# Reordered set-up of the Mamba and windowed-attention phases: first layer norm issued ahead of the constants, and the zeroing of the query tiles split over two engines

A Trainium2 kernel in raw Bass, reviewed for correctness before it was run.

## The reference

~~~python
import numpy as np
import jax
import jax.numpy as jnp
def _softmax(x, axis=-1):
    return jax.nn.softmax(x, axis=axis)
def _gelu(x):
    return jax.nn.gelu(x, approximate=True)
def _silu(x):
    return jax.nn.silu(x)
def _sigmoid(x):
    return jax.nn.sigmoid(x)
def _layernorm(x, axis=-1, eps=1e-05):
    m = jnp.mean(x, axis=axis, keepdims=True)
    v = jnp.var(x, axis=axis, keepdims=True)
    return (x - m) / jnp.sqrt(v + eps)
def _scatter_add(tgt, idx, src, axis=0):
    return tgt.at[idx].add(src)
def _segment_sum(src, seg, n):
    return jax.ops.segment_sum(src, seg, n)
kernel_name = 'mk_macaron_d2_jaxref_r8_2c658b'
def setup_inputs(seed: int=0):
    np.random.seed(seed)
    _w = jnp.asarray
    def _L0_attn_setup():
        import jax, jax.numpy as jnp
        import numpy as np
        B_SZ, L, D_MODEL = (2, 256, 128)
        EXPAND, D_STATE, D_CONV = (2, 16, 4)
        D_INNER = EXPAND * D_MODEL
        DT_RANK = D_MODEL // 16
        def _layernorm(x, g, b, eps=1e-05):
            mu = x.mean(-1, keepdims=True)
            var = ((x - mu) ** 2).mean(-1, keepdims=True)
            return (x - mu) * jax.lax.rsqrt(var + eps) * g + b
        def _causal_dwconv(x, w, b):
            xt = x.transpose(0, 2, 1)
            k = w[:, None, :]
            y = jax.lax.conv_general_dilated(xt, k, window_strides=(1,), padding=[(D_CONV - 1, 0)], dimension_numbers=('NCH', 'OIH', 'NCH'), feature_group_count=D_INNER)
            return (y + b[None, :, None]).transpose(0, 2, 1)
        def _selective_scan(u, dt, A, Bm, C, D):
            def step(h, inp):
                u_t, dt_t, B_t, C_t = inp
                dA = jnp.exp(dt_t[..., None] * A)
                h = dA * h + (dt_t * u_t)[..., None] * B_t[:, None, :]
                y = jnp.einsum('bdn,bn->bd', h, C_t)
                return (h, y)
            h0 = jnp.zeros((u.shape[0], A.shape[0], A.shape[1]), u.dtype)
            xs = (u.transpose(1, 0, 2), dt.transpose(1, 0, 2), Bm.transpose(1, 0, 2), C.transpose(1, 0, 2))
            _, ys = jax.lax.scan(step, h0, xs)
            return ys.transpose(1, 0, 2) + u * D
        def _mamba_layer(x, p):
            xz = x @ p['in_proj_w']
            xi, z = jnp.split(xz, 2, axis=-1)
            xi = jax.nn.silu(_causal_dwconv(xi, p['conv_w'], p['conv_b']))
            xdb = xi @ p['x_proj_w']
            dt = xdb[..., :DT_RANK]
            Bm = xdb[..., DT_RANK:DT_RANK + D_STATE]
            C = xdb[..., DT_RANK + D_STATE:]
            dt = jax.nn.softplus(dt @ p['dt_proj_w'] + p['dt_proj_b'])
            A = -jnp.exp(p['A_log'])
            y = _selective_scan(xi, dt, A, Bm, C, p['D'])
            return y * jax.nn.silu(z) @ p['out_proj_w']
        key = jax.random.key(seed)
        ks = jax.random.split(key, 14)
        s = 0.02
        inp = {'x': jax.random.normal(ks[0], (B_SZ, L, D_MODEL), jnp.float32), 'ln_gamma': jnp.ones((D_MODEL,), jnp.float32), 'ln_beta': jnp.zeros((D_MODEL,), jnp.float32), 'in_proj_w': jax.random.normal(ks[1], (D_MODEL, 2 * D_INNER), jnp.float32) * s, 'conv_w': jax.random.normal(ks[2], (D_INNER, D_CONV), jnp.float32) * 0.2, 'conv_b': jnp.zeros((D_INNER,), jnp.float32), 'x_proj_w': jax.random.normal(ks[3], (D_INNER, DT_RANK + 2 * D_STATE), jnp.float32) * s, 'dt_proj_w': jax.random.normal(ks[4], (DT_RANK, D_INNER), jnp.float32) * DT_RANK ** (-0.5), 'dt_proj_b': jnp.log(jnp.expm1(jax.random.uniform(ks[5], (D_INNER,), jnp.float32, 0.001, 0.1))), 'A_log': jnp.log(jnp.broadcast_to(jnp.arange(1, D_STATE + 1, dtype=jnp.float32), (D_INNER, D_STATE))), 'D': jnp.ones((D_INNER,), jnp.float32), 'out_proj_w': jax.random.normal(ks[6], (D_INNER, D_MODEL), jnp.float32) * s, 'glu_w': jax.random.normal(ks[7], (D_MODEL, 2 * D_MODEL), jnp.float32) * s, 'glu_b': jnp.zeros((2 * D_MODEL,), jnp.float32)}
        return inp
    _L0_attn_in = _L0_attn_setup()
    def _L0_ffn_setup():
        import jax, jax.numpy as jnp
        import numpy as np
        B, S, D, E, K = (2, 256, 128, 8, 2)
        H = 4 * D
        key = jax.random.key(seed)
        ks = jax.random.split(key, 6)
        x = jax.random.normal(ks[0], (B, S, D), dtype=jnp.float32)
        lim_g = np.sqrt(6.0 / (D + E)).astype(np.float32)
        W_gate = jax.random.uniform(ks[1], (D, E), minval=-lim_g, maxval=lim_g, dtype=jnp.float32)
        lim1 = np.sqrt(1.0 / D).astype(np.float32)
        lim2 = np.sqrt(1.0 / H).astype(np.float32)
        W1 = jax.random.uniform(ks[2], (E, D, H), minval=-lim1, maxval=lim1, dtype=jnp.float32)
        b1 = jax.random.uniform(ks[3], (E, H), minval=-lim1, maxval=lim1, dtype=jnp.float32)
        W2 = jax.random.uniform(ks[4], (E, H, D), minval=-lim2, maxval=lim2, dtype=jnp.float32)
        b2 = jax.random.uniform(ks[5], (E, D), minval=-lim2, maxval=lim2, dtype=jnp.float32)
        return {'x': x, 'W_gate': W_gate, 'W1': W1, 'b1': b1, 'W2': W2, 'b2': b2}
    _L0_ffn_in = _L0_ffn_setup()
    def _L1_attn_setup():
        import jax, jax.numpy as jnp
        import numpy as np
        H = 16
        WIN = 64
        key = jax.random.key(seed)
        ks = jax.random.split(key, 4)
        B, S, D = (1, 512, 128)
        s = 1.0 / np.sqrt(D)
        x = jax.random.normal(ks[0], (B, S, D), jnp.float32)
        Wqkv = jax.random.normal(ks[1], (3 * D, D), jnp.float32) * s
        bqkv = jnp.zeros((3 * D,), jnp.float32)
        Wout = jax.random.normal(ks[2], (D, D), jnp.float32) * s
        bout = jnp.zeros((D,), jnp.float32)
        return {'x': x, 'Wqkv': Wqkv, 'bqkv': bqkv, 'Wout': Wout, 'bout': bout}
    _L1_attn_in = _L1_attn_setup()
    def _L1_ffn_setup():
        import jax, jax.numpy as jnp
        import numpy as np
        HIDDEN = 128
        INTER = 512
        N_EXPERTS = 8
        def geglu(x, w1, w2, w3):
            return jax.nn.gelu(x @ w1, approximate=False) * (x @ w2) @ w3
        key = jax.random.key(seed)
        ks = jax.random.split(key, 8)
        s = 0.02
        x = jax.random.normal(ks[0], (2, 256, HIDDEN), dtype=jnp.float32)
        w1s = jax.random.normal(ks[1], (HIDDEN, INTER), dtype=jnp.float32) * s
        w2s = jax.random.normal(ks[2], (HIDDEN, INTER), dtype=jnp.float32) * s
        w3s = jax.random.normal(ks[3], (INTER, HIDDEN), dtype=jnp.float32) * s
        W1 = jax.random.normal(ks[4], (N_EXPERTS, HIDDEN, INTER), dtype=jnp.float32) * s
        W2 = jax.random.normal(ks[5], (N_EXPERTS, HIDDEN, INTER), dtype=jnp.float32) * s
        W3 = jax.random.normal(ks[6], (N_EXPERTS, INTER, HIDDEN), dtype=jnp.float32) * s
        Wg = jax.random.normal(ks[7], (HIDDEN, N_EXPERTS), dtype=jnp.float32) * s
        return {'x': x, 'w1s': w1s, 'w2s': w2s, 'w3s': w3s, 'W1': W1, 'W2': W2, 'W3': W3, 'Wg': Wg}
    _L1_ffn_in = _L1_ffn_setup()
    _d = {'L0_attn_x': _L0_attn_in['x'], 'L0_attn_ln_gamma': _L0_attn_in['ln_gamma'], 'L0_attn_ln_beta': _L0_attn_in['ln_beta'], 'L0_attn_in_proj_w': _L0_attn_in['in_proj_w'], 'L0_attn_conv_w': _L0_attn_in['conv_w'], 'L0_attn_conv_b': _L0_attn_in['conv_b'], 'L0_attn_x_proj_w': _L0_attn_in['x_proj_w'], 'L0_attn_dt_proj_w': _L0_attn_in['dt_proj_w'], 'L0_attn_dt_proj_b': _L0_attn_in['dt_proj_b'], 'L0_attn_A_log': _L0_attn_in['A_log'], 'L0_attn_D': _L0_attn_in['D'], 'L0_attn_out_proj_w': _L0_attn_in['out_proj_w'], 'L0_attn_glu_w': _L0_attn_in['glu_w'], 'L0_attn_glu_b': _L0_attn_in['glu_b'], 'L0_ffn_W_gate': _L0_ffn_in['W_gate'], 'L0_ffn_W1': _L0_ffn_in['W1'], 'L0_ffn_b1': _L0_ffn_in['b1'], 'L0_ffn_W2': _L0_ffn_in['W2'], 'L0_ffn_b2': _L0_ffn_in['b2'], 'L1_attn_Wqkv': _L1_attn_in['Wqkv'], 'L1_attn_bqkv': _L1_attn_in['bqkv'], 'L1_attn_Wout': _L1_attn_in['Wout'], 'L1_attn_bout': _L1_attn_in['bout'], 'L1_ffn_w1s': _L1_ffn_in['w1s'], 'L1_ffn_w2s': _L1_ffn_in['w2s'], 'L1_ffn_w3s': _L1_ffn_in['w3s'], 'L1_ffn_W1': _L1_ffn_in['W1'], 'L1_ffn_W2': _L1_ffn_in['W2'], 'L1_ffn_W3': _L1_ffn_in['W3'], 'L1_ffn_Wg': _L1_ffn_in['Wg']}
    _x0 = _d['L0_attn_x']
    _d['L0_attn_x'] = jax.random.normal(jax.random.fold_in(jax.random.key(seed), 1), (8, 512, 128), dtype=_x0.dtype)
    del _x0
    return _d
def reference(L0_attn_x, L0_attn_ln_gamma, L0_attn_ln_beta, L0_attn_in_proj_w, L0_attn_conv_w, L0_attn_conv_b, L0_attn_x_proj_w, L0_attn_dt_proj_w, L0_attn_dt_proj_b, L0_attn_A_log, L0_attn_D, L0_attn_out_proj_w, L0_attn_glu_w, L0_attn_glu_b, L0_ffn_W_gate, L0_ffn_W1, L0_ffn_b1, L0_ffn_W2, L0_ffn_b2, L1_attn_Wqkv, L1_attn_bqkv, L1_attn_Wout, L1_attn_bout, L1_ffn_w1s, L1_ffn_w2s, L1_ffn_w3s, L1_ffn_W1, L1_ffn_W2, L1_ffn_W3, L1_ffn_Wg):
    def _L0_attn_ref(x, ln_gamma, ln_beta, in_proj_w, conv_w, conv_b, x_proj_w, dt_proj_w, dt_proj_b, A_log, D, out_proj_w, glu_w, glu_b):
        import jax, jax.numpy as jnp
        import numpy as np
        B_SZ, L, D_MODEL = (2, 256, 128)
        EXPAND, D_STATE, D_CONV = (2, 16, 4)
        D_INNER = EXPAND * D_MODEL
        DT_RANK = D_MODEL // 16
        def _layernorm(x, g, b, eps=1e-05):
            mu = x.mean(-1, keepdims=True)
            var = ((x - mu) ** 2).mean(-1, keepdims=True)
            return (x - mu) * jax.lax.rsqrt(var + eps) * g + b
        def _causal_dwconv(x, w, b):
            xt = x.transpose(0, 2, 1)
            k = w[:, None, :]
            y = jax.lax.conv_general_dilated(xt, k, window_strides=(1,), padding=[(D_CONV - 1, 0)], dimension_numbers=('NCH', 'OIH', 'NCH'), feature_group_count=D_INNER)
            return (y + b[None, :, None]).transpose(0, 2, 1)
        def _selective_scan(u, dt, A, Bm, C, D):
            def step(h, inp):
                u_t, dt_t, B_t, C_t = inp
                dA = jnp.exp(dt_t[..., None] * A)
                h = dA * h + (dt_t * u_t)[..., None] * B_t[:, None, :]
                y = jnp.einsum('bdn,bn->bd', h, C_t)
                return (h, y)
            h0 = jnp.zeros((u.shape[0], A.shape[0], A.shape[1]), u.dtype)
            xs = (u.transpose(1, 0, 2), dt.transpose(1, 0, 2), Bm.transpose(1, 0, 2), C.transpose(1, 0, 2))
            _, ys = jax.lax.scan(step, h0, xs)
            return ys.transpose(1, 0, 2) + u * D
        def _mamba_layer(x, p):
            xz = x @ p['in_proj_w']
            xi, z = jnp.split(xz, 2, axis=-1)
            xi = jax.nn.silu(_causal_dwconv(xi, p['conv_w'], p['conv_b']))
            xdb = xi @ p['x_proj_w']
            dt = xdb[..., :DT_RANK]
            Bm = xdb[..., DT_RANK:DT_RANK + D_STATE]
            C = xdb[..., DT_RANK + D_STATE:]
            dt = jax.nn.softplus(dt @ p['dt_proj_w'] + p['dt_proj_b'])
            A = -jnp.exp(p['A_log'])
            y = _selective_scan(xi, dt, A, Bm, C, p['D'])
            return y * jax.nn.silu(z) @ p['out_proj_w']
        p = dict(in_proj_w=in_proj_w, conv_w=conv_w, conv_b=conv_b, x_proj_w=x_proj_w, dt_proj_w=dt_proj_w, dt_proj_b=dt_proj_b, A_log=A_log, D=D, out_proj_w=out_proj_w)
        skip = x
        h = _layernorm(x, ln_gamma, ln_beta)
        h = _mamba_layer(h, p)
        h = jax.nn.gelu(h, approximate=False)
        g = h @ glu_w + glu_b
        h = g[..., :D_MODEL] * jax.nn.sigmoid(g[..., D_MODEL:])
        return h + skip
    def _L0_ffn_ref(x, W_gate, W1, b1, W2, b2):
        import jax, jax.numpy as jnp
        import numpy as np
        B, S, D, E, K = (2, 256, 128, 8, 2)
        H = 4 * D
        gate = jnp.einsum('bsd,de->bse', x, W_gate)
        kth = jax.lax.top_k(gate, K)[0][..., -1:]
        mask = jax.nn.softmax(jnp.where(gate >= kth, gate, -jnp.inf), axis=-1)
        h = jax.nn.relu(jnp.einsum('bsd,edh->bseh', x, W1) + b1)
        y = jnp.einsum('bseh,ehd->bsed', h, W2) + b2
        return (y * mask[..., None]).mean(axis=-2)
    def _L1_attn_ref(x, Wqkv, bqkv, Wout, bout):
        import jax, jax.numpy as jnp
        import numpy as np
        H = 16
        WIN = 64
        B, S, D = x.shape
        d = D // H
        pads = WIN // 2
        C = WIN
        N = S // C
        L = C + WIN - 1
        qkv = (x @ Wqkv.T + bqkv).reshape(B, S, 3, H, d).transpose(2, 0, 3, 1, 4)
        q, k, v = (qkv[0], qkv[1], qkv[2])
        kp = jnp.pad(k, ((0, 0), (0, 0), (pads, pads), (0, 0)))
        vp = jnp.pad(v, ((0, 0), (0, 0), (pads, pads), (0, 0)))
        idx = jnp.arange(N)[:, None] * C + jnp.arange(L)[None, :]
        kb = kp[:, :, idx, :]
        vb = vp[:, :, idx, :]
        qc = q.reshape(B, H, N, C, d)
        scores = jnp.einsum('bhncd,bhnld->bhncl', qc, kb) / np.sqrt(d).astype(np.float32)
        c = jnp.arange(C)[:, None]
        j = jnp.arange(L)[None, :]
        band = (j >= c) & (j < c + WIN)
        scores = jnp.where(band, scores, -jnp.inf)
        attn = jax.nn.softmax(scores, axis=-1)
        o = jnp.einsum('bhncl,bhnld->bhncd', attn, vb).reshape(B, H, S, d)
        o = o.transpose(0, 2, 1, 3).reshape(B, S, D)
        return o @ Wout.T + bout
    def _L1_ffn_ref(x, w1s, w2s, w3s, W1, W2, W3, Wg):
        import jax, jax.numpy as jnp
        import numpy as np
        HIDDEN = 128
        INTER = 512
        N_EXPERTS = 8
        def geglu(x, w1, w2, w3):
            return jax.nn.gelu(x @ w1, approximate=False) * (x @ w2) @ w3
        B, T, C = x.shape
        xf = x.reshape(-1, C)
        shared = geglu(xf, w1s, w2s, w3s)
        logits = xf @ Wg
        idx = jnp.argmax(logits, axis=-1)
        final = jnp.zeros_like(xf)
        for e in range(N_EXPERTS):
            y = geglu(xf, W1[e], W2[e], W3[e])
            final = final + jnp.where((idx == e)[:, None], y, 0.0)
        return (shared + final).reshape(B, T, C)
    x = L0_attn_x
    x = x + 0.5 * _L0_ffn_ref(_layernorm(x, axis=-1), L0_ffn_W_gate, L0_ffn_W1, L0_ffn_b1, L0_ffn_W2, L0_ffn_b2)
    x = x + _L0_attn_ref(_layernorm(x, axis=-1), L0_attn_ln_gamma, L0_attn_ln_beta, L0_attn_in_proj_w, L0_attn_conv_w, L0_attn_conv_b, L0_attn_x_proj_w, L0_attn_dt_proj_w, L0_attn_dt_proj_b, L0_attn_A_log, L0_attn_D, L0_attn_out_proj_w, L0_attn_glu_w, L0_attn_glu_b)
    x = x + 0.5 * _L0_ffn_ref(_layernorm(x, axis=-1), L0_ffn_W_gate, L0_ffn_W1, L0_ffn_b1, L0_ffn_W2, L0_ffn_b2)
    x = x + 0.5 * _L1_ffn_ref(_layernorm(x, axis=-1), L1_ffn_w1s, L1_ffn_w2s, L1_ffn_w3s, L1_ffn_W1, L1_ffn_W2, L1_ffn_W3, L1_ffn_Wg)
    x = x + _L1_attn_ref(_layernorm(x, axis=-1), L1_attn_Wqkv, L1_attn_bqkv, L1_attn_Wout, L1_attn_bout)
    x = x + 0.5 * _L1_ffn_ref(_layernorm(x, axis=-1), L1_ffn_w1s, L1_ffn_w2s, L1_ffn_w3s, L1_ffn_W1, L1_ffn_W2, L1_ffn_W3, L1_ffn_Wg)
    return x
_drawn_inputs = setup_inputs
def setup_inputs(seed=0):
    import zlib
    import numpy as np
    out = dict(_drawn_inputs(seed))
    spreads = {'L0_attn_ln_gamma': (1.0, 0.2),
     'L0_attn_ln_beta': (0.0, 0.1),
     'L0_attn_conv_b': (0.0, 0.1),
     'L0_attn_D': (1.0, 0.2),
     'L0_attn_glu_b': (0.0, 0.1),
     'L1_attn_bqkv': (0.0, 0.1),
     'L1_attn_bout': (0.0, 0.1)}
    factors = {}
    for name, (base, spread) in spreads.items():
        noise = np.random.default_rng([zlib.crc32(name.encode()), seed]).standard_normal(out[name].shape)
        drawn = base * np.exp(spread * noise) if base else spread * noise
        out[name] = jnp.asarray(drawn.astype(out[name].dtype))
    for name, factor in factors.items():
        out[name] = (out[name] * factor).astype(out[name].dtype)
    return out
~~~

## The kernel before

This version passed the check below.

Parts that the change does not touch are left out, as marked.

~~~python
from contextlib import ExitStack
import numpy as np
import concourse.bass as bass
from concourse import mybir
F32 = mybir.dt.float32
F32R = mybir.dt.float32r
ALU = mybir.AluOpType
ACT = mybir.ActivationFunctionType
AX = mybir.AxisListType
NSEQ, SEQ, D = 8, 512, 128
P = 128
NT = SEQ // P
EPS = 1e-5
E = 8
HID = 512
HC = HID // P
INNER, NST, RANK, TAPS = 256, 16, 8, 4
NH = INNER // P
HEADS, WIN = 16, 64
HD = D // HEADS
HG = 4
QB = 32
PAD = WIN // 2
KW = 96
ENGINES = ("pe", "act", "dve", "pool", "sp")
HEADROOM = 1 << 14
class Sems:
    def __init__(self, nc, ctx):
        self.nc, self.ctx = nc, ctx
        self.sem = {e: ctx.enter_context(nc.semaphore("done_" + e)) for e in ENGINES}
        self.at = {e: HEADROOM for e in ENGINES}
        self.started = False
    def dma(self, name, start):
        self.sem[name] = self.ctx.enter_context(self.nc.semaphore("dma_" + name))
        self.at[name] = start
class Steps:
    def __init__(self):
        self.steps = []
    def add(self, engine, name, emit, after=()):
        self.steps.append((engine, name, emit, after.split() if isinstance(after, str) else list(after), False))
    def dma(self, name, emit, after="", engine="sp"):
        self.steps.append((engine, name, emit, after.split(), True))
def run(nc, sems, before=None, loop=None, count=0, after=None):
# ... lines 44 to 67 left out
    new_engines, sems.started = not sems.started, True
    def emit_all(part, n, per, engine, eng, i):
        waited = {}
        for who, name, emit, after_, is_dma in part.steps:
            if who != engine:
                continue
            for a in after_:
# ... lines 75 to 81 left out
                key, value = (s, inside), base[s] + rel
                if waited.get(key, -HEADROOM) >= value:
                    continue
                waited[key] = value
                eng.wait_ge(sems.sem[s], i * per[s] + value if inside else value)
            emit(eng, i).then_inc(sems.sem[name if is_dma else engine], 16 if is_dma else 1)
    def stream(engine):
        def body(eng):
            if new_engines:
# ... lines 91 to 179 left out
def ffn0(nc, sems, C, bank, xin, xout, w, spare=0):
    with ExitStack() as ctx:
        def sb(name, shape, dt=F32):
            return ctx.enter_context(nc.sbuf_tensor(name + w["tag"], shape, dt))
        T = ln_tiles(sb)
# ... lines 185 to 201 left out
        NR = 4
        hf = [sb(f"hf{r}", [P, SEQ]) for r in range(NR)]
        HB, YB = bank[0:4], bank[4:6]
        TB, GB = bank[6], bank[7]
# ... lines 206 to 212 left out
        for e in range(E):
            split_weight(wl, f"w{e}", w["up"](e), raw[e % 4][:], up_hi[:, e, :], up_lo[:, e, :], f"w{e - 4}.lo" if e >= 4 else "")
            wl.dma(f"wd{e}", (lambda e: lambda eng, i: eng.dma_start(dn[:, e, :, :], w["down"](e)))(e))
        def prep(st, par, ahead, q):
            n = f"p{q}" if ahead else f"s{q}"
            last = lambda names: before_first(names) if ahead else ""
# ... lines 219 to 253 left out
        for q in range(2):
# ... lines 255 to 271 left out
            bias.add("dve", f"c{q}.acc", lambda eng, i, q=q: eng.tensor_tensor(acc[q][:], acc[q][:], GB[:].rearrange("p (k d) -> p k d", d=D), ALU.add), f"c{q}.mm a{q}.2")
            def nm(kind, j, dj=0):
                k = j - dj
                return f"{kind}{q}.{k}" if k >= 0 else f"{kind}{1 - q}.{k + len(jobs)}{back}"
# ... lines 276 to 304 left out
            LEAD = 2
# ... lines 306 to 319 left out
def consts(nc, sems, sb):
    C = dict(ident=sb("ident", [P, P]), eps=sb("eps", [P, 1]), one=sb("one", [P, 1]), pow2=sb("pow2", [P, E]))
# ... lines 322 to 342 left out
def mamba(nc, sems, C, bank, xin, xout, a):
    with ExitStack() as ctx:
        def sb(name, shape, dt=F32):
            return ctx.enter_context(nc.sbuf_tensor(name + "_m", shape, dt))
        def two(name, shape, dt=F32):
            return [sb(name + str(p), shape, dt) for p in range(2)]
        T = ln_tiles(sb)
# ... lines 350 to 379 left out
        RA, RP = 8, 4
# ... lines 381 to 388 left out
        SB, SC, SY, SX = bank[0:2], bank[2:4], bank[4:6], bank[6:8]
        GAM, BET, CB, DV, DB, = 0, 1, 2, 4, 6
# ... lines 391 to 425 left out
        def prep(q, start=False):
# ... lines 427 to 451 left out
            def inp(c):
                X = SX[(c + 1) % 2]
                busy = {0: last(f"{prev}.v0{back} go{q}.0"), 1: ""}.get(c) if c < 2 else f" {n}.e{c - 2}"
                st.add("pe", f"{n}.in{c}", lambda eng, i: eng.matmul(X[:], w_in[:, c * P:(c + 1) * P], hT[:], start=True, stop=True), f"{n}.h" + busy)
            def gate_or_inner(c):
                X = SX[(c + 1) % 2]
# ... lines 458 to 523 left out
        def tail(q, end=False):
            tag = "e." if end else ""
            back = "@1" if q == 1 and not end else ""
            half = 1 - q
            other = "" if end or half else "@1"
            out = []
            def put(*steps):
                out.append([(e, tag + n, f, af.split(), d) for e, n, f, af, d in steps])
            prev = lambda name: f"{name}" if end else name + other
            for h in range(NH):
                put(("dve", f"yd{q}.{h}", (lambda h: lambda eng, i: eng.scalar_tensor_tensor(y2[h][:], u[q][:, h, :], cols[:, DV + h:DV + h + 1], SY[h][:], ALU.mult, ALU.add))(h),
                     f"ys{q}.{2 * NST - NH + h}{back} {prev(f'op{1 - q}')}" + ("" if end else " s.mem"), False))
                put(("dve", f"y2{q}.{h}", (lambda h: lambda eng, i: eng.tensor_tensor(y2[h][:], y2[h][:], sz[q][:, h, :], ALU.mult))(h), f"{tag}yd{q}.{h}", False))
            def outp(eng, i):
                for h in range(NH):
                    x = eng.matmul(SX[0][:], w_out[:, h, :], y2[h][:], start=h == 0, stop=h == NH - 1)
                return x
            ready = "p0.v1 p0.v0" if end else before_first(f"p{q ^ 1}.v1" + ("@1" if half == 0 else "") + f" p{q ^ 1}.v0" + ("@1" if half == 0 else ""))
            put(("pe", f"op{q}", outp, f"{tag}y2{q}.0 {tag}y2{q}.1 " + ready, False))
            put(("act", f"gT{q}", lambda eng, i: eng.activation(gT[:], SX[0][:], ACT.Gelu), f"{tag}op{q} " + prev(f"gl{1 - q}"), False))
            glus = (SX[1], SX[0])
            def glu(eng, i):
# ... lines 546 to 548 left out
                    x = eng.matmul(dst, ones[:], b_glu[:], start=False, stop=True)
                return x
            put(("pe", f"gl{q}", glu, f"{tag}gT{q}", False))
            G = [t[:].rearrange("p (k c) -> p k c", k=2) for t in glus]
            put(*[("act", f"sg{q}.{k}", (lambda k: lambda eng, i: eng.activation(sg[:, 2 * k:2 * k + 2, :], G[k][:, :, D:2 * D], ACT.Sigmoid))(k),
                   f"{tag}gl{q} " + prev(f"go{1 - q}.1"), False) for k in range(2)])
            for k in range(2):
                put(("dve", f"go{q}.{k}", (lambda k: lambda eng, i: eng.tensor_tensor(o[q][:, 2 * k:2 * k + 2, :], G[k][:, :, 0:D], sg[:, 2 * k:2 * k + 2, :], ALU.mult))(k),
                     f"{tag}sg{q}.{k} " + (f"st{q}" if end else f"st{q}@1"), False))
            put(("dve", f"fin{q}", lambda eng, i: eng.tensor_tensor(o[q][:], o[q][:], skip[q][:], ALU.add), f"{tag}go{q}.0 {tag}go{q}.1", False))
            row = lambda i: NSEQ if end else i * 2 + (1 - q)
            put(("sp", f"st{q}", lambda eng, i: eng.dma_start(tokens(xout, row(i)), o[q][:]), f"{tag}fin{q}", True))
            return out
        def memory(eng, i):
            for t in (u[1], sz[1], skip[1]):
                x = eng.memset(t[:], 0.0)
            return x
        st.add("pool", "s.mem0", memory)
        st.add("dve", "s.mem", lambda eng, i: [eng.memset(SY[h][:], 0.0) for h in range(NH)][-1], "s.mem0")
        needs = {"s0.h": ["cols"], "s0.in0": ["mw0"], "s0.u0": ["cols"], "s0.e0": ["z3"], "s0.c0.0": ["diag"], "s0.dtr": ["mw1"],
                 "s0.bc": ["mx0", "mx1", "mx2", "mx3"], "s0.dt0": ["mw2"], "s0.T": ["cols"], "s0.v0": ["cols"]}
        st.steps += [(e, nm, f, list(af) + needs.get(nm, []), d) for part in prep(0, True) for e, nm, f, af, d in part]
        loop = Steps()
        once = {"op1": ["mw3"], "gl1": ["mw4", "mw5", "z2"]}
        jobs = [(n, h) for n in range(NST) for h in range(NH)]
        NJ = len(jobs)
        AHEAD = 4
        LEAD = {("bb", 0), ("bb", 1), ("bc", 0)} | {("da", j) for j in range(AHEAD)}
        class Jobs:
            def __init__(self, now, start=False):
                self.now, self.start, self.out = now, start, []
            def ref(self, kind, G, j):
                total = NJ if kind in ("da", "db", "hs", "ph", "ys") else NST
                G, j = G + j // total, j % total
                back = -((G - ((kind, j) in LEAD)) // 2)
                if self.start:
                    return f"s.{kind}{G % 2}.{j}" if G >= 0 else ""
                name = f"{kind}{G % 2}.{j}" + (f"@{back}" if back else "")
                return name + (f" s.{kind}{G % 2}.{j}" if back and G == 0 and (kind, j) in LEAD else "")
            def ready(self, G):
                if self.start:
                    return "s0.du1 s0.spl1 s0.spl0"
                back = "@1" if G == 0 else ""
                return before_first(" ".join(f"p{G % 2}.{k}{back}" for k in ("du1", "spl1", "spl0")))
            def add(self, engine, kind, G, j, emit, after):
                self.out.append([(engine, ("s." if self.start else "") + f"{kind}{G % 2}.{j}", emit, after.split(), False)])
            def bcast_b(self, G, n):
                G, n = G + n // NST, n % NST
# ... lines 597 to 607 left out
            def times_b(self, G, j):
                G, j = G + j // NJ, j % NJ
                n, h = jobs[j]
                B = in_b(j)
                self.add("dve", "db", G, j, lambda eng, i: eng.tensor_tensor(B[:], du[G % 2][:, h, :], SB[n % 2][:], ALU.mult), self.ref("bb", G, n))
            def scan(self, G, j):
                B = in_b(j)
# ... lines 615 to 620 left out
            def ysum(self, G, j):
                n, h = jobs[j]
                y_free = "" if n else f"yd{1 - G % 2}.{h}"
                self.add("pe", "ys", G, j, lambda eng, i: eng.matmul(SY[h][:], C["ident"][:], ph[j % RP][:], start=n == 0, stop=n == NST - 1, skip_group_check=True),
                         self.ref("ph", G, j) + " " + y_free)
        assert NJ % RA == 0 and NJ % RP == 0 and NJ % 4 == 0
        in_b = lambda j: db[j % 4]
        lead = Jobs(0, start=True)
# ... lines 629 to 632 left out
        lead.bcast_c(0, 0)
        st.steps += [(e, nm, f, list(af) + {"s.bb0.0": ["sel"], "s.da0.0": ["a.neg"]}.get(nm, []), d) for part in lead.out for e, nm, f, af, d in part]
        for q in range(2):
            J = Jobs(q)
# ... lines 637 to 664 left out
def attention(nc, sems, C, bank, xin, xout, a):
    NB = SEQ // QB
    KP = SEQ + 2 * PAD
    BB = 4
    UB = 2 * BB
    GU = HG * NB // UB
    NU = 2 * GU
    VW = HG * HD + 1
    PVW = 96
    with ExitStack() as ctx:
        def sb(name, shape, dt=F32):
            return ctx.enter_context(nc.sbuf_tensor(name + "_a", shape, dt))
        T = ln_tiles(sb)
# ... lines 678 to 680 left out
        b_rows, b_cols = sb("b_rows", [2 * HG, P]), sb("b_cols", [P, 2 * HG])
        b_vo, b_all = sb("b_vo", [1, 2 * D]), sb("b_all", [P, 2, D])
        ones = sb("ones", [1, P])
        band = sb("band", [P, KW])
        own = sb("own", [P, HG * HD])
        fold = sb("fold", [P, QB])
        xp, xn = sb("xp", [P, NT, D]), sb("xn", [P, NT, D])
        xT = sb("xT", [P, KP])
        two = lambda name, shape: [sb(name + str(p), shape) for p in range(2)]
        qd = [[sb(f"qd{p}{g}", [P, NB, HG, QB]) for g in range(HG)] for p in range(2)]
        kT = [[sb(f"kT{p}{g}", [P, KP]) for g in range(HG)] for p in range(2)]
        vb = two("vb", [KW, NB * HG * VW + PVW - VW])
        vb4 = [v[:, 0:NB * HG * VW].rearrange("p (b g c) -> p b g c", b=NB, g=HG) for v in vb]
        s = [sb(f"s{r}", [P, UB, KW]) for r in range(4)]
        mx = [sb(f"mx{r}", [P, UB]) for r in range(4)]
        pT = two("pT", [KW, UB, P])
        rc = two("rc", [P, UB])
        o1 = two("o1", [P, UB, HG * HD])
        oT = sb("oT", [P, SEQ])
        o = two("o", [P, NT, D])
        BS, BT, BO, BZ, BX = bank[0:2], bank[2:4], bank[4], bank[5], bank[6:8]
        st = Steps()
        wT = a["L1_attn_Wqkv"]
        heads = lambda w: w[:].rearrange("p g (r c) -> p (g r) c", r=HG)[:, :, 0:HD]
        st.add("pool", "z0", lambda eng, i: eng.memset(w_q[:], 0.0))
        st.add("pool", "z1", lambda eng, i: eng.memset(w_k[:], 0.0))
        st.add("pool", "z2", lambda eng, i: eng.memset(b_rows[:], 0.0))
        for k, w in enumerate((w_q, w_k)):
            st.dma(f"mx{k}", lambda eng, i, k=k, w=w: eng.dma_start(heads(w), wT[:, k * D:(k + 1) * D].rearrange("p (h c) -> p h c", c=HD)), f"z{k}")
            st.dma(f"mv{k}", lambda eng, i, k=k: eng.dma_start(b_rows[k * HG:(k + 1) * HG, :].rearrange("g (r c) -> g r c", r=HG)[:, :, 0:HD],
                                                             a["L1_attn_bqkv"][k * D:(k + 1) * D].rearrange("(g r c) -> g r c", g=HG, r=HG)), "z2")
        st.dma("mw0", lambda eng, i: eng.dma_start(w_v[:], wT[:, 2 * D:3 * D]))
        st.dma("mw1", lambda eng, i: eng.dma_start(w_o[:], a["L1_attn_Wout"]))
        st.dma("mw2", lambda eng, i: eng.dma_start(b_vo[:, 0:D], a["L1_attn_bqkv"][2 * D:3 * D].rearrange("(o n) -> o n", o=1)))
        st.dma("mw3", lambda eng, i: eng.dma_start(b_vo[:, D:2 * D], a["L1_attn_bout"].rearrange("(o n) -> o n", o=1)))
        st.add("pe", "bT", lambda eng, i: eng.transpose(BX[0][:, 0:2 * HG], b_rows[:], C["ident"][0:2 * HG, 0:2 * HG]), "mv0 mv1")
        st.add("dve", "b_cols", lambda eng, i: eng.tensor_copy(b_cols[:], BX[0][:, 0:2 * HG]), "bT")
        st.add("pool", "ones", lambda eng, i: eng.memset(ones[:], 1.0))
        st.add("pe", "ball", lambda eng, i: eng.matmul(BX[1][:, 0:2 * D], ones[:], b_vo[:], start=True, stop=True), "ones mw2 mw3")
        st.add("dve", "b_all", lambda eng, i: eng.tensor_copy(b_all[:].rearrange("p a d -> p (a d)"), BX[1][:, 0:2 * D]), "ball")
        st.add("pool", "c0", lambda eng, i: eng.memset(band[:], 0.0))
        st.add("pool", "c1", lambda eng, i: eng.memset(own[:], 0.0))
        st.add("pool", "c2", lambda eng, i: eng.memset(fold[:], 0.0))
        def quadrants(name, emit, after):
            for r in range(HG):
                last = r == HG - 1
                st.add("pool", name if last else f"{name}.{r}", lambda eng, i, r=r: emit(eng, r, slice(32 * r, 32 * r + 32)), after if r == 0 else f"{name}.{r - 1}")
        quadrants("c3", lambda eng, r, p: eng.affine_select(out=band[p, :], in_=band[p, :], compare_op=ALU.is_ge, fill=-1e30, base=0,
                                                          pattern=[[1, KW]], channel_multiplier=-1), "c2")
        quadrants("c4", lambda eng, r, p: eng.affine_select(out=band[p, :], in_=band[p, :], compare_op=ALU.is_ge, fill=-1e30, base=WIN - 1,
                                                          pattern=[[-1, KW]], channel_multiplier=1), "c3")
        quadrants("c5", lambda eng, r, p: eng.memset(own[p, HD * r:HD * r + HD], 1.0), "c4")
        quadrants("c6", lambda eng, r, p: eng.affine_select(out=fold[p, :], in_=fold[p, :], compare_op=ALU.not_equal, fill=1.0, base=0,
                                                          pattern=[[-1, QB]], channel_multiplier=1), "c5")
        st.add("pool", "c7", lambda eng, i: eng.memset(xT[:, 0:PAD], 0.0), "c6")
        st.add("pool", "c8", lambda eng, i: eng.memset(xT[:, PAD + SEQ:], 0.0))
        def zeros(eng, i):
            for p in range(2):
                for g in range(HG):
                    eng.memset(kT[p][g][:, 0:PAD], 0.0)
                    eng.memset(kT[p][g][:, PAD + SEQ:], 0.0)
                x = eng.memset(vb[p][:], 1.0)
            return x
        st.add("pool", "c9", zeros, "c8")
        def qzeros(eng, i):
            for p in range(2):
                for g in range(HG):
                    x = eng.memset(qd[p][g][:], 0.0)
            return x
        st.add("dve", "mq", qzeros)
        st.add("pool", "s.pe1.15", lambda eng, i: eng.memset(pT[1][:], 1.0))
        st.add("pool", "s.om.14", lambda eng, i: eng.memset(o1[0][:], 0.0))
        st.add("pool", "s.ob.1", lambda eng, i: eng.memset(o[1][:], 0.0))
        st.add("dve", "s.bz", lambda eng, i: eng.memset(BZ[:], 0.0))
        def ln(part, name, after):
            layernorm(part, name, xp, xn, T, after[0], after[1])
        def load_x(part, name, group, after=""):
            part.dma(name, lambda eng, i: eng.dma_start(xp[:], tokens(xin, group(i))), after)
        USES = [("T", "xT"), ("m0", "e0"), ("m1", "e1"), ("op", "r"), ("m2", "e2"), ("m3", "e3"), ("vm0", "v0"), ("vm1", "v1"),
                ("vm2", "v2"), ("vm3", "v3"), ("m4", "e4"), ("m5", "e5"), ("m6", "e6"), ("m7", "e7")]
        def bx(name):
            return BX[[u[0] for u in USES].index(name) % 2]
        def bank_free(name, half, start):
            k = [u[0] for u in USES].index(name) - 2
            if start:
                skip = k - 2 if k >= 0 and USES[k][0] == "op" else k
                return f"s.{USES[skip][1]}.0" if skip >= 0 else ""
            if k >= 0:
                h, back = half, ""
            else:
                h, back = 1 - half, "" if half else "@1"
            return f"{USES[k][1]}.{1 - h}{back}"
        def prep(q, start=False):
            half, tag = 1 - q, "s." if start else ""
            steps = {}
            def put(engine, name, emit, after):
                steps[name] = (engine, f"{tag}{name}.{q}", emit, after.split(), False)
            me = lambda name: f"{tag}{name}.{q}"
            free = lambda name: bank_free(name, half, start)
            sc_free = lambda g: "" if start else f"sc1.{GU * q + 2 * g + 1}" + ("@1" if q or g == 0 else "")
            v_free = "" if start else f"pv1.{GU * q + GU - 1}"
            put("pe", "T", transposes(bx("T"), xn, C["ident"]), (me("ln.out") + (f" s.ln.out.1" if q else "") + " " + free("T")) if start else f"ln.out.{q}" + ("@1 s.ln.out.1 " if q else " ") + free("T"))
            old = "" if start else f"m7.{1 - q}" + ("" if half else "@1")
            put("act", "xT", lambda eng, i: eng.copy(xT[:, PAD:PAD + SEQ], bx("T")[:]), me("T") + " " + old)
            for k in range(2 * HG):
                g, w = k // 2, k % 2
                X, W = bx(f"m{k}"), (w_q, w_k)[w]
                put("pe", f"m{k}", (lambda X, W, g: lambda eng, i: eng.matmul(X[:], W[:, g, :], xT[:, PAD:PAD + SEQ], start=True, stop=True))(X, W, g),
                    me("xT") + " " + free(f"m{k}"))
                if w == 0:
                    def evac(eng, i, X=X, g=g):
                        for r in range(HG):
                            p = slice(32 * r, 32 * r + 32)
                            x = eng.activation(qd[q][g][p, :, r, :], X[p, :].rearrange("p (b q) -> p b q", q=QB), ACT.Identity, bias=b_cols[p, g:g + 1])
                        return x
                    put("act", f"e{k}", evac, f"{me(f'm{k}')} {sc_free(g)}")
                else:
                    bias = b_cols[:, HG + g:HG + g + 1]
                    put("dve", f"e{k}", (lambda X, g, bias: lambda eng, i: eng.tensor_scalar(kT[q][g][:, PAD:PAD + SEQ], X[:], bias, None, ALU.add))(X, g, bias),
                        f"{me(f'm{k}')} {sc_free(g)}")
            for k in range(NB // BB):
                X = bx(f"vm{k}")
                def vals(eng, i, X=X, k=k):
                    for j in range(BB):
                        b = BB * k + j
                        x = eng.matmul(X[0:KW, j * D:(j + 1) * D], xT[:, b * QB:b * QB + KW], w_v[:], start=True, stop=True)
                    return x
                put("pe", f"vm{k}", vals, me("xT") + " " + free(f"vm{k}"))
                put("dve", f"v{k}", (lambda X, k: lambda eng, i: eng.tensor_tensor(
                    vb4[q][:, BB * k:BB * k + BB, :, 0:VW - 1], X[0:KW, :].rearrange("p (b g c) -> p b g c", b=BB, g=HG),
                    b_all[0:KW, 0:1, :].rearrange("p a (g c) -> p a g c", g=HG).to_broadcast([KW, BB, HG, VW - 1]), ALU.add))(X, k),
                    f"{me(f'vm{k}')} {v_free}")
            put("dve", "vz0", lambda eng, i: eng.memset(vb4[q][0:PAD, 0, :, 0:VW - 1], 0.0), me("v0"))
            put("dve", "vz1", lambda eng, i: eng.memset(vb4[q][KW - PAD:KW, NB - 1, :, 0:VW - 1], 0.0), me("v3"))
            return steps
        scale = float(1.0 / np.sqrt(np.float32(HD)))
        LEAD = dict(sc0=-2, sc1=-2, sm0=-2, sm1=-2, mx=-2, sb=-2, ex=-2, pt0=0, pt1=0, pe0=0, pe1=0, pv0=1, pv1=1, rc=1, on=1, om=1, ot=2)
        def ref(slot, *wanted):
            out = []
            for kind, u in wanted:
                back = -((u + LEAD[kind]) // NU)
                assert back >= 0 and u + LEAD[kind] <= slot
                out.append(f"{kind}.{u % NU}" + (f"@{back}" if back else ""))
            return " ".join(out)
        def scores(part, u, ready, start=False):
            tag, slot = ("s." if start else ""), u - 2
            q, g, half = u // GU % 2, u % GU // 2, u % 2
            S, M = s[u % 4], mx[u % 4]
            me = lambda kind: f"{tag}{kind}.{u % NU}"
            r = lambda *x: "" if start else w(ref(slot, *x))
            for c in range(2):
                X = BS[c]
                def mm(eng, i, X=X, c=c):
                    for j in range(BB):
                        b = half * UB + c * BB + j
                        x = eng.matmul(X[:, j * KW:(j + 1) * KW], qd[q][g][:, b, :, :].rearrange("p r q -> p (r q)"), kT[q][g][:, b * QB:b * QB + KW], start=True, stop=True)
                    return x
                bank = r((f"sm{c}", u - 1)) if not start else f"s.sm{c}.{u - 1}" if u else ""
                part.add("pe", me(f"sc{c}"), mm, f"{ready} {bank}")
                part.add("dve", me(f"sm{c}"), lambda eng, i, X=X, c=c: eng.scalar_tensor_tensor(
                    S[:, c * BB:(c + 1) * BB, :], X[:, 0:BB * KW].rearrange("p (b k) -> p b k", k=KW), scale, band[:, None, :].to_broadcast([P, BB, KW]), ALU.mult, ALU.add),
                    me(f"sc{c}") + " " + r(("pt1", u - 4)))
            part.add("dve", me("mx"), lambda eng, i: eng.reduce_max(M[:], S[:], AX.X), me("sm1"))
            part.add("dve", me("sb"), lambda eng, i: eng.tensor_tensor(S[:], S[:], M[:, :, None].to_broadcast([P, UB, KW]), ALU.subtract), me("mx"))
            part.add("act", me("ex"), lambda eng, i: eng.activation(S[:], S[:], ACT.Exp), me("sb"))
        def turn(part, u):
            S, W = s[u % 4], pT[u % 2]
# ... lines 848 to 855 left out
        def outputs(part, slot, tag=""):
            u = slot - 1
            q, g, half = u // GU % 2, u % GU // 2, u % 2
            W, Z, R = pT[u % 2], o1[u % 2], rc[u % 2]
            me = lambda kind: f"{tag}{kind}.{u % NU}"
            r = (lambda *x: w(ref(slot, *x))) if not tag else (lambda *x: " ".join(f"{k}.{v}" for k, v in x))
            values = (f"v3.{q} vz0.{q} vz1.{q}" if tag or (q == 1 and 0 <= u) else f"v3.{q}@1 vz0.{q}@1 vz1.{q}@1")
            for c in range(2):
                def pv(eng, i, c=c):
                    for j in range(BB):
                        b = half * UB + c * BB + j
                        at, v = (c * BB + j) * VW, (b * HG + g) * VW
                        x = eng.matmul(BO[:, at:at + PVW], W[:, c * BB + j, :], vb[q][:, v:v + PVW], start=True, stop=True)
                    return x
                part.add("pe", me(f"pv{c}"), pv, r((f"pe{c}", u)) + " " + r(("on", u - 1)) + " " + w(values))
            O = BO[:, 0:UB * VW].rearrange("p (b c) -> p b c", c=VW)
            part.add("dve", me("rc"), lambda eng, i: eng.reciprocal(R[:], O[:, :, VW - 1]), me("pv1"))
            part.add("dve", me("on"), lambda eng, i: eng.tensor_tensor(Z[:], O[:, :, 0:VW - 1], R[:, :, None].to_broadcast([P, UB, HG * HD]), ALU.mult),
                     me("rc") + " " + r(("ot", u - 2)))
            part.add("dve", me("om"), lambda eng, i: eng.tensor_tensor(Z[:], Z[:], own[:, None, :].to_broadcast([P, UB, HG * HD]), ALU.mult), me("on"))
        def gather(part, slot, om, tag=""):
            u = slot - 2
            g, half = u % GU // 2, u % 2
            Z = o1[u % 2]
            def ot(eng, i):
# ... lines 881 to 883 left out
                return x
            first = u % GU == 0 and not tag
            part.add("pe", f"{tag}ot.{u % NU}", ot, om + (f" oc.{1 - u // GU % 2}" if first else "") + " s.bz")
        def project(part, q, slot, tag=""):
            me = lambda name: f"{tag}{name}.{q}"
            ot = f"{tag}ot.{GU * q + GU - 1}" if tag or q == 0 else f"ot.{GU * q + GU - 1}"
            prev = "op.0" if q == 0 else "op.0@1"
            half = 1 - q
            old = f"op.{1 - q}" + ("@1" if q == 1 else "")
            copy = ("act", me("oc"), lambda eng, i: eng.copy(oT[:], BZ[:]), (ot + " " + (old if not tag else "op.0")).split(), False)
            def proj(eng, i):
                for k in range(NT):
                    t = slice(k * P, (k + 1) * P)
                    x = eng.matmul(bx("op")[:, t], oT[:, t], w_o[:], start=True, stop=True)
                return x
            free = bank_free("op", half, False) if not tag else "e7.0 e6.0"
            mm = ("pe", me("op"), proj, f"{me('oc')} {free}".split(), False)
            add = ("dve", me("r"), lambda eng, i: eng.tensor_tensor(o[q][:], o[q][:], bx("op")[:].rearrange("p (k d) -> p k d", d=D), ALU.add),
                   (me("op") + " " + ("ob.1" if tag else w("ob.1@1") if q else "ob.0")).split(), False)
            row = lambda i: NSEQ if tag else i * 2 + (1 - q)
            store = ("sp", me("st"), lambda eng, i: eng.dma_start(tokens(xout, row(i)), o[q][:]), [me("r")], True)
            return copy, mm, add, store
        load_x(st, "s.x.0", lambda i: 0)
        ln(st, "s.ln0", ("s.x.0", ""))
        load_x(st, "s.x.1", lambda i: 1, "s.ln0.out")
        start = prep(0, True)
        needs = {"m0": ["mx0", "mx1", "c8", "b_all"], "e0": ["b_cols", "mq"], "e1": ["b_cols", "c9"], "vm0": ["mw0", "c8"], "v0": ["c9", "b_all"], "T": ["b_cols"]}
        order = [x for pair in USES if pair[0] != "op" for x in pair] + ["vz0", "vz1"]
        for name in order:
            e, n, f, af, d = start[name]
            af = [x for x in af if x != "s.ln.out.0"] + (["s.ln0.out"] if name == "T" else []) + needs.get(name, [])
            st.steps.append((e, n, f, af, d))
        layernorm(st, "s.ln1", xp, xn, T, "s.x.1", "s.T.0")
        load_x(st, "s.x.2", lambda i: 2, "s.ln1.out")
        for u in range(2):
            scores(st, u, "s.e0.0 s.e1.0 c6", start=True)
        alias = {"ln.out.1": "s.ln1.out", "x.0": "s.x.2", "pe0.15": "s.pe1.15", "v3.1": "c9"}
        names = {x[1] for x in st.steps}
        def w(wanted):
            out = []
            for n in wanted.split():
                out.append(n)
                base = n.partition("@")[0]
                start = alias.get(base, "s." + base)
                if "@" in n and start in names:
                    out.append(start)
            return " ".join(out)
        loop = Steps()
        for slot in range(NU):
            q, k = slot // GU, slot % GU
            side = prep(1 - q)
            for name, (e, n, f, af, d) in side.items():
                af = [("ln.out.1@1" if x == "ln.out.1" and q == 0 else x) for x in af if x != "s.ln.out.1"]
                side[name] = (e, n, f, w(" ".join(af)).split(), d)
            turn_of = {0: ["T"], 1: ["m0", "m1"], 2: ["op", "m2", "m3"], 3: ["vm0", "vm1"], 4: ["vm2", "vm3"], 5: ["m4", "m5"], 6: ["m6", "m7"]}
            queue = []
            for name in turn_of.get(k, []):
                if name == "op":
                    queue.append(list(project(None, 1 - q, slot)))
                else:
                    reader = dict(USES)[name]
                    queue.append([side[name], side[reader]] + [side[z] for z in {"v0": ["vz0"], "v3": ["vz1"]}.get(reader, [])])
            own_steps = Steps()
            v = slot + 2
            g = v % GU // 2
# ... lines 949 to 951 left out
            sc = own_steps.steps
            own_steps = Steps()
            turn(own_steps, slot)
            tr = own_steps.steps
            own_steps = Steps()
            outputs(own_steps, slot)
            pv = own_steps.steps
            own_steps = Steps()
            gather(own_steps, slot, w(ref(slot, ("om", slot - 2))))
            pieces = [sc[0:2], sc[2:6], tr[0:2], tr[2:4] + sc[6:7], pv[0:1], pv[1:], own_steps.steps]
            for n, piece in enumerate(pieces):
                loop.steps += piece
                if n in (1, 3, 5) and queue:
                    loop.steps += queue.pop(0)
            if k == GU - 1:
                layernorm(loop, f"ln{q}", xp, xn, T, w(f"x.{q}" + ("@1" if q == 0 else "")), f"T.{1 - q}")
                loop.steps[-1] = (loop.steps[-1][0], f"ln.out.{q}") + loop.steps[-1][2:]
                loop.dma(f"x.{1 - q}", (lambda q: lambda eng, i: eng.dma_start(xp[:], tokens(xin, (i * 2 + (q + 3)) % NSEQ)))(q), f"ln.out.{q}")
            if k == 4:
                loop.dma(f"ox.{q}", (lambda q: lambda eng, i: eng.dma_start(o[q][:], tokens(xin, group_of(i, q))))(q), "st.0@1" if q == 0 else "st.1")
                loop.add("pool", f"ob.{q}", (lambda q: lambda eng, i: eng.tensor_tensor(o[q][:], o[q][:], b_all[:, 1:2, :].to_broadcast([P, NT, D]), ALU.add))(q), f"ox.{q}")
        end = Steps()
        outputs(end, NU, "e.")
        gather(end, NU, "om.14", "e.")
# ... lines 976 to 979 left out
RT = NSEQ * NT + E
SPARE = 2
XS_TILES = SPARE + RT
TILES = NSEQ * NT
CLEAR = 6
def clear_rows(nc, sems, xs):
    with ExitStack() as ctx:
        zero = ctx.enter_context(nc.sbuf_tensor("zero", [P, CLEAR, D], F32))
# ... lines 988 to 993 left out
def ffn1(nc, sems, C, bank, xin, xout, w, xs, ys):
    NU, U = 2, 4
    with ExitStack() as ctx:
        def sb(name, shape, dt=F32):
            return ctx.enter_context(nc.sbuf_tensor(name + w["tag"], shape, dt))
        U32, I32 = mybir.dt.uint32, mybir.dt.int32
        two = lambda name, shape, dt=F32: [sb(name + str(p), shape, dt) for p in range(2)]
        T = ln_tiles(sb)
# ... lines 1002 to 1029 left out
        HB, HT, XB, YB = bank[0:4], bank[4:6], bank[6], bank[7]
# ... lines 1031 to 1139 left out
        def shared_down(j):
            q, c = jobs[j]
            Y = HT[q]
# ... lines 1143 to 1158 left out
        LEAD = dict(ld=-4, T=-2, xh=-2, xl=-2, up=0, g=0, f=0, ht=1, hc=1, dn=2, yc=2, st=2)
        def tile_loop():
# ... lines 1161 to 1181 left out
            def down(part, name, h, row, after):
                t, r = (h - 2) % U, h % 2
                def dn_(eng, i):
                    e = regs["down"][h]
                    W = lambda c: dn[:, bass.ds(e, 1), c, :].rearrange("p a n -> p (a n)")
# ... lines 1187 to 1201 left out
            for h in range(U):
                r = h % 2
                def up(eng, i, h=h, r=r):
# ... lines 1205 to 1208 left out
                    W = lambda t: t[:, bass.ds(e, 1), :].rearrange("p a n -> p (a n)")
# ... lines 1210 to 1231 left out
        for g in range(NSEQ):
# ... lines 1233 to 1236 left out
            A, R = acc_all[:, t0:t0 + NT, :], xn_all[:, t0:t0 + NT, :]
# ... lines 1238 to 1241 left out
NAMES = ["L0_attn_x", "L0_attn_ln_gamma", "L0_attn_ln_beta", "L0_attn_in_proj_w", "L0_attn_conv_w", "L0_attn_conv_b",
# ... lines 1243 to 1246 left out
TRANSPOSED = ("L1_attn_Wqkv", "L1_attn_Wout")
def program(nc, a, out):
    with ExitStack() as ctx:
        sems = Sems(nc, ctx)
        C = consts(nc, sems, lambda name, shape, dt=F32: ctx.enter_context(nc.sbuf_tensor(name, shape, dt)))
        bank = [ctx.enter_context(nc.psum_tensor(f"bank{b}", [P, SEQ], F32)) for b in range(8)]
        x = [a["L0_attn_x"]] + [nc.dram_tensor(f"x{k}", [NSEQ * SEQ, D], F32, kind="Internal").ap() for k in range(1, 5)]
        x[2] = nc.dram_tensor("x2s", [(NSEQ + 1) * SEQ, D], F32, kind="Internal").ap()
        x5 = nc.dram_tensor("x5", [(NSEQ + 1) * SEQ, D], F32, kind="Internal").ap()
        xs = nc.dram_tensor("xs", [XS_TILES * P, D], F32, kind="Internal").ap()
        ys = nc.dram_tensor("ys", [XS_TILES * P, D], F32, kind="Internal").ap()
# ... lines 1258 to 1265 left out
def kernel(**inputs):
# ... lines 1267 to 1270 left out
    for name in NAMES:
# ... lines 1272 to 1278 left out
        a[name] = nc.dram_tensor("in_" + name, v.shape, mybir.dt.from_np(v.dtype), kind="ExternalInput").ap()
    out = nc.dram_tensor("out_0", [NSEQ * SEQ, D], F32, kind="ExternalOutput").ap()
# ... lines 1281 to 1284 left out
~~~

## The change

The set-up before each phase's loop should start the first sequence's load and layer norm at once, instead of queueing them behind weight loads and constant building. In `mamba`, the parts of `prep(0, True)` before `s0.T` go to the front of the step list. In `attention`, `s.x.0` and `s.ln0` go to the front. The single VectorE step that zeroed all eight `qd` tiles becomes eight steps, three on VectorE and five on GpSimd, and each set-up evacuation into `qd` waits only for the zeroing it needs.

~~~diff
--- before.py
+++ after.py
@@ -566,9 +566,12 @@
         st.add("pool", "s.mem0", memory)
         st.add("dve", "s.mem", lambda eng, i: [eng.memset(SY[h][:], 0.0) for h in range(NH)][-1], "s.mem0")
         needs = {"s0.h": ["cols"], "s0.in0": ["mw0"], "s0.u0": ["cols"], "s0.e0": ["z3"], "s0.c0.0": ["diag"], "s0.dtr": ["mw1"],
                  "s0.bc": ["mx0", "mx1", "mx2", "mx3"], "s0.dt0": ["mw2"], "s0.T": ["cols"], "s0.v0": ["cols"]}
-        st.steps += [(e, nm, f, list(af) + needs.get(nm, []), d) for part in prep(0, True) for e, nm, f, af, d in part]
+        parts = prep(0, True)
+        norms = next(k for k, part in enumerate(parts) if part and part[0][1] == "s0.T")
+        st.steps = [x for part in parts[:norms] for x in part] + st.steps
+        st.steps += [(e, nm, f, list(af) + needs.get(nm, []), d) for part in parts[norms:] for e, nm, f, af, d in part]
         loop = Steps()
         once = {"op1": ["mw3"], "gl1": ["mw4", "mw5", "z2"]}
         jobs = [(n, h) for n in range(NST) for h in range(NH)]
         NJ = len(jobs)
@@ -741,14 +744,11 @@
                     eng.memset(kT[p][g][:, PAD + SEQ:], 0.0)
                 x = eng.memset(vb[p][:], 1.0)
             return x
         st.add("pool", "c9", zeros, "c8")
-        def qzeros(eng, i):
-            for p in range(2):
-                for g in range(HG):
-                    x = eng.memset(qd[p][g][:], 0.0)
-            return x
-        st.add("dve", "mq", qzeros)
+        for n, (p, g) in enumerate((p, g) for p in range(2) for g in range(HG)):
+            engine = "dve" if n < 3 else "pool"
+            st.add(engine, f"mq{p}{g}", lambda eng, i, p=p, g=g: eng.memset(qd[p][g][:], 0.0))
         st.add("pool", "s.pe1.15", lambda eng, i: eng.memset(pT[1][:], 1.0))
         st.add("pool", "s.om.14", lambda eng, i: eng.memset(o1[0][:], 0.0))
         st.add("pool", "s.ob.1", lambda eng, i: eng.memset(o[1][:], 0.0))
         st.add("dve", "s.bz", lambda eng, i: eng.memset(BZ[:], 0.0))
@@ -792,9 +792,10 @@
                         for r in range(HG):
                             p = slice(32 * r, 32 * r + 32)
                             x = eng.activation(qd[q][g][p, :, r, :], X[p, :].rearrange("p (b q) -> p b q", q=QB), ACT.Identity, bias=b_cols[p, g:g + 1])
                         return x
-                    put("act", f"e{k}", evac, f"{me(f'm{k}')} {sc_free(g)}")
+                    zero = "mq13" if not start else ""
+                    put("act", f"e{k}", evac, f"{me(f'm{k}')} {sc_free(g)} {zero}")
                 else:
                     bias = b_cols[:, HG + g:HG + g + 1]
                     put("dve", f"e{k}", (lambda X, g, bias: lambda eng, i: eng.tensor_scalar(kT[q][g][:, PAD:PAD + SEQ], X[:], bias, None, ALU.add))(X, g, bias),
                         f"{me(f'm{k}')} {sc_free(g)}")
@@ -902,13 +903,15 @@
                    (me("op") + " " + ("ob.1" if tag else w("ob.1@1") if q else "ob.0")).split(), False)
             row = lambda i: NSEQ if tag else i * 2 + (1 - q)
             store = ("sp", me("st"), lambda eng, i: eng.dma_start(tokens(xout, row(i)), o[q][:]), [me("r")], True)
             return copy, mm, add, store
-        load_x(st, "s.x.0", lambda i: 0)
-        ln(st, "s.ln0", ("s.x.0", ""))
+        first = Steps()
+        load_x(first, "s.x.0", lambda i: 0)
+        ln(first, "s.ln0", ("s.x.0", ""))
+        st.steps = first.steps + st.steps
         load_x(st, "s.x.1", lambda i: 1, "s.ln0.out")
         start = prep(0, True)
-        needs = {"m0": ["mx0", "mx1", "c8", "b_all"], "e0": ["b_cols", "mq"], "e1": ["b_cols", "c9"], "vm0": ["mw0", "c8"], "v0": ["c9", "b_all"], "T": ["b_cols"]}
+        needs = {"m0": ["mx0", "mx1", "c8", "b_all"], "e0": ["b_cols", "mq00"], "e2": ["mq01"], "e4": ["mq02"], "e6": ["mq03"], "e1": ["b_cols", "c9"], "vm0": ["mw0", "c8"], "v0": ["c9", "b_all"], "T": ["b_cols"]}
         order = [x for pair in USES if pair[0] != "op" for x in pair] + ["vz0", "vz1"]
         for name in order:
             e, n, f, af, d = start[name]
             af = [x for x in af if x != "s.ln.out.0"] + (["s.ln0.out"] if name == "T" else []) + needs.get(name, [])
~~~

## The check

The check is the build for the chip, then a run in the instruction-level simulator with its race detector on. The run must end, and the outputs must be finite and agree with the reference within bounds. The ways it can end:

A. it passes
B. a data race: two accesses to the same memory (SBUF, PSUM or DRAM) that nothing orders, a PSUM bank conflict among them
C. a semaphore race: a wait that different increments can meet, or an increment or clear that is not ordered with a wait and can change what the wait sees
D. deadlock or hang: instructions wait on each other for ever, whether the build finds the cycle, the simulator stops, or the run times out
E. NaN or inf turns up in an output or on the way
F. wrong values: finite, but they differ from the reference by more than the check allows
G. a read of memory that was never written or still holds another tile's data, or an access out of bounds
H. the build refuses the kernel: no space, an operand or instruction that the hardware rules do not allow, or a check of the builder such as low-precision accumulation
I. the chip stops the program with an error

## The review, before the run

**Zeroing of `qd` against its writers (attention).** This is the riskiest part, because the old single `mq` on VectorE covered all eight tiles. The enumeration runs 00, 01, 02, 03, 10, 11, 12, 13. With `n < 3` on VectorE, `mq00` to `mq02` are VectorE steps, and `mq03` and `mq10` to `mq13` are GpSimd steps.

The set-up calls `prep(0, True)`, so it writes `qd[0][g]` from `e0`, `e2`, `e4` and `e6`, with g = k // 2. The new `needs` gives `e0` `mq00`, `e2` `mq01`, `e4` `mq02` and `e6` `mq03`. All four match in index and tile.

In the loop, slots 0 to 7 call `prep(1)` and write `qd[1][g]`. Each of these ScalarE steps now carries `mq13`. That is the last GpSimd zeroing, and GpSimd has one cumulative counter, so reaching its value also covers `mq10` to `mq12`. Slots 8 to 15 rewrite `qd[0]`, which is already covered by the set-up waits and `sc_free`.

**Readers of `qd`.** Score matmuls read whole blocks, including zeros that the evacuation never writes. They wait for the evacuation (`"s.e0.0 s.e1.0 c6"` in the set-up). The evacuation waited for the memset, so the order carries through. No byte of `qd` is left unwritten.

**Resolving `mq13` from inside the loop.** `w()` passes a name without `@` through unchanged. The loop already waits on set-up steps such as `s.bz` and `c9`, and `run` has the form `i * per[s] + value if inside else value`. The wait is therefore a constant one that stays satisfied on every trip.

**Counts.** The split adds two VectorE and five GpSimd increments to the set-up. Bases come from step position, so waits shift with them. No DMA semaphore is added.

**Moved attention layer norm.** `s.x.0` has no predecessor, and `s.ln0` depends on it. `xp`, `xn` and the layer-norm scratch are not touched by any visible constant step. The first PSUM write after the norm is `T` into `BX[0]`, which still waits for `b_cols`. `m0` into `BX[1]` still waits for `b_all`. `s.x.1` still waits for `s.ln0.out` before it overwrites `xp`. `names` is built after the prepend, so the aliases still resolve.

**Deadlock.** The moved steps stand first on their engines and need only the load and each other. The new memsets have no waits. `mx0` and `mv0` on SP still wait for GpSimd memsets that depend on nothing later. No cycle appears.

**Moved Mamba parts.** The moved parts skip the `needs` lookup. The entries concern the transpose, projections, convolution, dt and B/C work, which should all come from `s0.T` onward. `parts[norms:]` includes `s0.T` itself, so its `cols` wait is kept. `s.mem0` clears only `u[1]`, `sz[1]` and `skip[1]`, and does not touch sequence 0.

**Phase boundary.** The activation load is now the first DMA and reads DRAM stored by the previous phase. The old attention set-up already issued waitless memsets (`z0`) and weight loads into reused SBUF. That is safe only if each phase ends with its stores finished, so the earlier load should be covered too. The code that does this is not shown.

**Python scope.** The new lambdas bind `p=p, g=g`. `first` inside `gather` is a separate local. The memset shape and dtype are unchanged, and GpSimd touches only SBUF here.

**Numerics.** The arithmetic is the same; only order and engine change.

**Least trusted place.** This is the Mamba cut: `next(... part[0][1] == "s0.T")` needs a part that starts with exactly that step. It also needs every earlier part to be free of set-up constants and shared staging buffers. The body of `prep` is hidden, so this rests on inference.

Chances: A 0.89, B 0.04, C 0.01, D 0.02, E 0.005, F 0.01, G 0.01, H 0.01, I 0.005.

Forecast: A.

## The result

The version passed the check.

## Which parts matter

Each of these was run through the same check:

- the change without its part at lines 570 to 570 (from `st.steps += [(e, nm, f, list(af) + needs.get(nm, []), d) for part in p`) of the kernel before: passed the check
- the change without its part at lines 796 to 796 (from `put("act", f"e{k}", evac, f"{me(f'm{k}')} {sc_free(g)}")`) of the kernel before: passed the check

## Why

**Zeroing `qd[0]` against the set-up evacuations.** An evacuation writes only quadrant `r` of `qd[q][g][p, :, r, :]`. The zeros in the other positions must land first and must not land later. The old list had `mq` only on `e0`, which was enough because one step covered all eight tiles and `e2`, `e4` and `e6` follow `e0` on ScalarE.

The split removes that cover, and the new `needs` restores it tile by tile: `"e0": ["b_cols", "mq00"], "e2": ["mq01"], "e4": ["mq02"], "e6": ["mq03"]`. With `n < 3` on VectorE, `mq03` is the first of five GpSimd memsets. The waits on `e0` and `e6` are the two that no other printed edge covers. `m2` waits for `s.e1.0` through `bank_free`, a VectorE step behind `mq02`, so `e2` and `e4` were ordered already; `b_cols` and `b_all` stand before `mq00`, so they do not cover `e0`. The other GpSimd wait visible among these evacuations is `c9`, on `e1`, and `c9` stands before `mq03` in the GpSimd stream, so it proves nothing about `mq03`. Leaving out the `e6` entry would let the memset run against the evacuation, a race on `qd[0][3]` (not run).

**Zeroing `qd[1]` against the loop.** The change adds `zero = "mq13" if not start else ""`. The run without this part also passed, so another edge must already order the two, and the printed code has one:

- In slot 0, `outputs` has u = -1. `ref` gives `pe0.15@1`, and `w` adds its alias `s.pe1.15`.
- `s.pe1.15` is a GpSimd step added right after the `mq` steps. Each step adds 1 to one GpSimd counter, so its value includes all five GpSimd zeroings.
- The PE therefore passes this wait at `pv0` of slot 0. `m0.1` is a PE step of slot 1, later in the same stream, and `e0.1` waits for `m0.1`.

The later evacuations follow on ScalarE. The `mq13` wait states directly a fact that already held. As far as the printed code shows, it would become necessary if the `s.pe1.15` and `s.om.14` memsets moved ahead of the `mq` steps, or to another engine (not run).

**Moving steps to the front.** Engines run their steps in list order, so a step moved forward must not wait, directly or through other engines, on something that now stands behind it on its own engine. The attention change moves only `s.x.0` and the `s.ln0` steps. `s.T.0` stays behind `bT` on the PE. Had it moved too, it would wait at the head of the PE stream for `b_cols`, which waits for `bT` behind it: a deadlock (not run). The loads of `xp` stay ordered: `s.x.1` still waits for `s.ln0.out`.

**The Mamba cut.** `norms` finds the part whose first step is `s0.T`. Parts before it skip the `needs` lookup, while `s0.T` itself keeps `cols`. The build succeeded, so the `next(...)` search found its part. Moving the cut past `s0.T` and the projections without applying `needs` would drop their waits on `cols` and the weights (not run). The run without this part also passed, so the move is not needed for correctness.

**What is not settled.** The body of `prep` in `mamba`, `layernorm`, and the start and end of a phase in `run` are left out. That the moved steps need no set-up constant, and that the earlier load of `xin` follows the previous phase's stores, rests on the passing check. No run removed the `mq00` to `mq03` waits.

## On a chip

The pass gives no time on a chip, so whether the earlier layer norm and the split zeroing save anything is open; no measurement is shown. The order across engines rests on completion counts, and the GPSIMD engine reference in the Trainium skill states that an instruction there completes only when all eight cores are done, which supports waiting on `mq03` and `s.pe1.15`; no chip run is shown.

## The review in hindsight

The forecast was right. The deciding step was matching each evacuation to its tile: "`needs` gives `e0` `mq00`, `e2` `mq01`, `e4` `mq02` and `e6` `mq03`". That is where the split could have lost an order that the single `mq` step used to give.

Its reading of the single cumulative GpSimd counter, and of `w()` passing `mq13` through unchanged, also holds.

One point was incomplete. The review rests the order of `qd[1]` on the `mq13` wait alone. The run without that wait passed. Following `pe0.15@1` through `alias` to `s.pe1.15`, a GpSimd step behind `mq13`, would have shown that the PE already waits past the zeroing in slot 0, before `m0.1`. This does not weaken the forecast, but it shows that `mq13` carried no weight; of the new waits, those on `e0` and `e6` are the ones that no other printed edge covers.

The Mamba cut was named as the least trusted place for a fair reason, since the body of `prep` is left out.

## What to carry to other kernels

When one set-up step is split over several engines, list every consumer that was covered only by following the first consumer in program order, and give each the wait it now needs. With one cumulative counter per compute engine whose steps complete in order, a wait covers the compute steps earlier in that engine's stream and nothing later, so check the position of the awaited step. When steps move to the front of in-order streams, check that none waits, directly or through another engine, on a step left behind it in its own stream. A part whose removal still passes may be redundant because another edge already orders the same accesses, so find that edge before relying on it.
